# A change to a kernel

A Trainium2 kernel in raw Bass. Each change is traced through the code before it is run; then its result is given, and at the end why.

## The inputs

The reference program's inputs, by name, type and shape:

~~~text
x: float32 [3125, 160]
src: int32 [100000]
dst: int32 [100000]
edge_attr_3: float32 [100000, 3]
edge_attr_4: float32 [100000, 4]
edge_attr_64: float32 [100000, 64]
edge_attr_8: float32 [100000, 8]
node_vec1: float32 [3125, 1]
L0_gnn_Wsc0: float32 [64, 64]
L0_gnn_Wsc1: float32 [32, 32]
L0_gnn_Wl1_0: float32 [64, 64]
L0_gnn_Wl1_1: float32 [32, 32]
L0_gnn_Wfc1: float32 [8, 64]
L0_gnn_Wfc2: float32 [64, 64]
L0_gnn_Wfc3: float32 [64, 192]
L0_gnn_Wl2_s: float32 [96, 64]
L0_gnn_Wl2_v: float32 [96, 32]
L0_gnn_Wa: float32 [96, 1]
L1_gnn_W_skip0: float32 [64, 96]
L1_gnn_W_skip1: float32 [32, 32]
L1_gnn_W_nl0: float32 [64, 64]
L1_gnn_W_nl1: float32 [32, 32]
L1_gnn_W_fc1: float32 [64, 64]
L1_gnn_W_fc2: float32 [64, 224]
L1_gnn_W_out_s: float32 [96, 96]
L1_gnn_W_out_v: float32 [128, 32]
~~~

## The kernel

This version passes the check below. Parts that the changes do not touch are left out, as marked.

~~~python
from contextlib import ExitStack
import concourse.bass as bass
from concourse import mybir
from concourse.alu_op_type import AluOpType as ALU
F32 = mybir.dt.float32
I32 = mybir.dt.int32
ACT = mybir.ActivationFunctionType
AX = mybir.AxisListType
N, E = 3125, 100000
FT = 5
P = 128
NT = -(-N // P)
NP = NT * P
NC = NT // FT
assert NT % FT == 0
S, V = 64, 32
D = S + 3 * V
G = 4
NGRP = -(-E // (P * G))
NGRP += NGRP % 2
TILES = NGRP * G
# ... lines 22 to 35 stand in the diff
ROOT_AT = 10
CHUNK = (0, 32, 160)
WF2_PARTS = ((0, 0, 160, 32), (0, 32, 0, 64), (1, 0, 64, 96), (1, 96, 192, 32),
# ... lines 39 to 46 left out
def since(eng, sem, count):
    if not isinstance(count, int) or count > 0:
        eng.wait_ge(sem, count)
def settled(eng, sem, count, passed):
    since(eng, sem, count)
    if not isinstance(count, int):
        eng.sem_inc(passed, 1)
def steps(eng, total, body, first, unroll):
    first = min(-(-first // unroll) * unroll, total)
    last = max(first, total // unroll * unroll)
# ... lines 57 to 64 left out
def idle_matmuls(pe, bank, square, count, times=4):
    for _ in range(count):
        pe.matmul(bank, square, square.unsqueeze(1).to_broadcast([P, times, P]), start=True, stop=True)
def lagged(s, j, r, lag, unroll):
    return s - lag, j + (r - lag) // unroll, (r - lag) % unroll
def runs(u, total):
    return not isinstance(u, int) or 0 <= u < total
def gnn_kernel(nc, t, out):
    top = ExitStack()
    with top:
        def sb(ctx, name, shape, dt=F32):
            return ctx.enter_context(nc.sbuf_tensor(name, shape, dt))
        def pb(ctx, name, shape, dt=F32):
            return ctx.enter_context(nc.psum_tensor(name, shape, dt))
        def sem(ctx, name):
            return ctx.enter_context(nc.semaphore(name))
        src_f = sb(top, "src_f", [P, TILES])
        rel_f = sb(top, "rel_f", [P, TILES])
        dst_f = sb(top, "dst_f", [P, TILES])
        src_i = sb(top, "src_i", [P, TILES], I32)
        pad_off = sb(top, "pad_off", [P, TILES])
# ... lines 86 to 91 stand in the diff
        f1 = sb(top, "f1", [P, NT, D])
        xres = sb(top, "xres", [P, NT, D])
        a_col = sb(top, "a_col", [P, NT])
        a2_col = sb(top, "a2_col", [P, NT])
        win_ok = sb(top, "win_ok", [P, 1], I32)
        mv = sb(top, "mv", [P, NT, 2])
        rstd = sb(top, "rstd", [P, NT])
        ntmp = sb(top, "ntmp", [P, 2, NT])
        wf1 = sb(top, "wf1", [P, P])
        wf2 = sb(top, "wf2", [P, 3, P])
        ro_raw = sb(top, "ro_raw", [P, 3, 96])
        ro_s = sb(top, "ro_s", [P, 96])
        ro_v = sb(top, "ro_v", [P, 2, 96])
        passed = sem(top, "passed")
        passed_g = sem(top, "passed_g")
        def rows(dram, tile):
            return dram[bass.ds(tile * P, P), :]
# ... lines 109 to 123 stand in the diff
            ones = sb(c1, "ones", [P, P])
            ext = sb(c1, "ext", [P, 6])
            w_s = sb(c1, "w_s", [S, 2, S])
            w_v = sb(c1, "w_v", [96, 2, 96])
            w_s2 = sb(c1, "w_s2", [S, 2, S])
            w_v2 = sb(c1, "w_v2", [96, 2, 96])
            xt_s = sb(c1, "xt_s", [S, NP])
            xt_v = sb(c1, "xt_v", [96, NP])
            frow = sb(c1, "frow", [P, 2, FT, D])
            ps_n = [pb(c1, f"ps_n{i}", [P, 512]) for i in range(2)]
            ps_e = pb(c1, "ps_e", [P, 512])
            idx_in, tile_in, lane_ok = sem(c1, "idx_in"), sem(c1, "tile_in"), sem(c1, "lane_ok")
            dirs_in, dirs_ready, dirs_out, ones_out = (sem(c1, n) for n in ("dirs_in", "dirs_ready", "dirs_out", "ones_out"))
            dsq_done, droot_done = sem(c1, "dsq_done"), sem(c1, "droot_done")
            wn_zero, wn_in, wn_scaled = sem(c1, "wn_zero"), sem(c1, "wn_in"), sem(c1, "wn_scaled")
            x_in, a_in = sem(c1, "x_in"), sem(c1, "a_in")
            xt_in = sem(c1, "xt_in")
            f_out = [sem(c1, f"f_out{i}") for i in range(2)]
            consts = sem(c1, "consts")
            conv, ext_done, cnt_ps = sem(c1, "conv"), sem(c1, "ext_done"), sem(c1, "cnt_ps")
            n_ready, f_ready, res_ready = sem(c1, "n_ready"), sem(c1, "f_ready"), sem(c1, "res_ready")
            zeroed, dv = sem(c1, "zeroed"), sem(c1, "dv")
            block = c1.enter_context(nc.Block())
            @block.sync
            def _(sp):
                sp.dma_start(src_i[:, :], t["src_col"]).then_inc(idx_in, 16)
                sp.dma_start(dst_i[:, :], t["dst_col"]).then_inc(idx_in, 16)
                sp.dma_start(base_i[:, :], t["dst_first"][0:1, :].to_broadcast([P, NGRP])).then_inc(idx_in, 16)
                sp.dma_start(tile_i[:, :], t["tile_first"][0:1, :].to_broadcast([P, TILES])).then_inc(tile_in, 16)
                for k in range(G):
                    sp.dma_start(slot_i[32 * k:32 * k + 32, :],
                                 t["slot_first"][k:k + 1, :].to_broadcast([32, NGRP])).then_inc(tile_in, 16)
# ... lines 156 to 177 left out
            def _(pool):
                pool.memset(w_v[:, :, :], 0.0).then_inc(wn_zero, 1)
# ... lines 180 to 185 stand in the diff
                pool.wait_ge(consts, 2)
                pool.affine_select(out=ident[:, :], in_=ident[:, :], compare_op=ALU.not_equal, fill=1.0,
# ... lines 188 to 196 stand in the diff
                pe.wait_ge(xt_in, 32)
                for u in range(NT):
# ... lines 199 to 201 left out
                    parts = ps_n[r][:, 0:320].rearrange("p (k f) -> p k f", k=2)
                    here = slice(u * P, u * P + P)
                    pe.matmul(parts[:, :, 0:S], xt_s[:, here], w_s2[:, :, :], start=True, stop=True)
                    pe.matmul(parts[:, :, S:D], xt_v[:, here], w_v2[:, :, :], start=True, stop=True).then_inc(n_ready, 1)
# ... lines 206 to 209 left out
            def _(act):
# ... lines 211 to 214 left out
                act.activation(w_s2[:, :, :], w_s[:, :, :], ACT.Copy, scale=1.0 / 8.0).then_inc(wn_scaled, 1)
                act.activation(w_v2[:, :, :], w_v[:, :, :], ACT.Copy, scale=float(V) ** -0.5).then_inc(wn_scaled, 1)
                act.wait_ge(a_in, 16)
                for u in range(NT):
                    m, at = divmod(u, FT)
# ... lines 220 to 227 left out
                    act.activation(frow[:, m % 2, at, :], ps_n[u % 2][:, 0:D], ACT.Copy,
                                   scale=a_col[:, u:u + 1]).then_inc(f_ready, 1)
# ... lines 230 to 236 left out
            def _(dve):
                done = [0]
                def link(ins):
                    done[0] += 1
                    ins.then_inc(dv, 1)
                    dve.wait_ge(dv, done[0])
# ... lines 243 to 245 left out
                dve.tensor_copy(base_f[:, :], base_i[:, :]).then_inc(conv, 1)
                dve.wait_ge(conv, 3)
                link(dve.tensor_tensor(rel_f[:, :].rearrange("p (g k) -> p g k", k=G),
                                       dst_f[:, :].rearrange("p (g k) -> p g k", k=G),
                                       base_f[:, :].unsqueeze(2).to_broadcast([P, NGRP, G]), ALU.subtract))
                dve.wait_ge(a_in, 16)
                dve.tensor_tensor(a2_col[:, :], a_col[:, :], a_col[:, :], ALU.mult)
                link(dve.tensor_reduce(ext[:, 0:1], rel_f[:, :], AX.X, ALU.max))
                link(dve.tensor_reduce(ext[:, 1:2], rel_f[:, :], AX.X, ALU.min))
                link(dve.tensor_scalar(ext[:, 0:1], ext[:, 0:1], float(WIN), None, ALU.is_ge))
# ... lines 256 to 262 stand in the diff
                link(dve.tensor_reduce(ext[:, 4:5], tile_f[:, :], AX.X, ALU.min))
                link(dve.tensor_scalar(ext[:, 3:4], ext[:, 3:4], float(W8), None, ALU.is_ge))
# ... lines 265 to 274 stand in the diff
                    dve.wait_ge(dirs_in, 16 * ROW_PARTS[h][-1] + 16)
                    link(dve.tensor_tensor(sq, dirs[:, 0:n, 0, :], dirs[:, 0:n, 0, :], ALU.mult))
                    link(dve.tensor_tensor(tmp, dirs[:, 0:n, 1, :], dirs[:, 0:n, 1, :], ALU.mult))
                def row_sums(h):
                    n = len(ROW_PARTS[h])
                    sq, tmp = dirn[:, 0, 0:n, :], dirn[:, 1, 0:n, :]
                    link(dve.tensor_tensor(sq, sq, tmp, ALU.add))
                    link(dve.tensor_tensor(tmp, dirs[:, 0:n, 2, :], dirs[:, 0:n, 2, :], ALU.mult))
                    dve.tensor_tensor(sq, sq, tmp, ALU.add).then_inc(dsq_done, 1)
# ... lines 284 to 288 left out
                def row_newton(h):
                    n = len(ROW_PARTS[h])
                    inv, tmp = dirr[:, 0, 0:n, :], dirr[:, 1, 0:n, :]
# ... lines 292 to 300 left out
                for u in range(NT):
                    dve.wait_ge(f_ready, u + 1)
                    dve.scalar_tensor_tensor(xres[:, u, :], ps_n[u % 2][:, D:2 * D], a_col[:, u:u + 1], xres[:, u, :],
                                             ALU.mult, ALU.add).then_inc(res_ready, 1)
                    for h in range(2):
                        at = u - ROOT_AT - 9 * h
# ... lines 307 to 318 left out
        with ExitStack() as cs:
            r_raw = sb(cacc, "r_raw", [P, 5, 96])
            r_s = sb(cacc, "r_s", [P, 2, 65])
            r_v = sb(cacc, "r_v", [P, 4, 96])
            c2 = ExitStack()
            w1 = sb(c2, "w1", [16, P])
            w2 = sb(c2, "w2", [P, P])
            w3 = sb(c2, "w3", [P, 192])
            w3raw = ro_raw[:, 0:2, :].rearrange("p a b -> p (a b)")
            ea8 = sb(c2, "ea8", [16, 2, 256])
            y = f1[:, :, :].rearrange("p a b -> p (a b)")[:, 0:4 * TILES].rearrange("p (a c) -> p a c", c=4)
            h1 = sb(c2, "h1", [P, 2, 256])
# ... lines 331 to 346 stand in the diff
            rz, r_in, r_ok = sem(cs, "rz"), sem(cs, "r_in"), sem(cs, "r_ok")
            z_ok, tab_out, hot_out = sem(cs, "z_ok"), sem(cs, "tab_out"), sem(cs, "hot_out")
            ea8_in = [sem(cs, f"ea8_in{i}") for i in range(2)]
            gath = [sem(cs, f"gath{i}") for i in range(4)]
# ... lines 351 to 356 stand in the diff
            c3 = ExitStack()
            bst = sb(c3, "bst", [P, NT, 6])
# ... lines 359 to 361 left out
            attr_in, sq_done, root_done = sem(cs, "attr_in"), sem(cs, "sq_done"), sem(cs, "root_done")
            square_done = sem(cs, "square_done")
            wnz, wn_in2 = sem(cs, "wnz"), sem(cs, "wn_in2")
# ... lines 365 to 370 left out
            ps_r = [pb(c3, f"ps_r{i}", [P, 512]) for i in range(3)]
            ps_x = [pb(c3, f"ps_x{i}", [P, 4, P]) for i in range(2)]
            ps_y = [pb(c3, f"ps_y{i}", [P, 512]) for i in range(2)]
            ps_idle = pb(c3, "ps_idle", [P, 512])
            r_ready, al_done, xp_done, bs_done, mv_done = (sem(cs, n) for n in ("r_ready", "al_done", "xp_done", "bs_done", "mv_done"))
            ln_var, ln_root, x1_done = sem(cs, "ln_var"), sem(cs, "ln_root"), sem(cs, "x1_done")
            tr_done, xt2_done, y_ready, y_done = (sem(cs, n) for n in ("tr_done", "xt2_done", "y_ready", "y_done"))
            y_out = [sem(cs, f"y_out{i}") for i in range(2)]
# ... lines 379 to 385 stand in the diff
            c4 = ExitStack()
            ea64 = sb(c4, "ea64", [P, 2, 256])
            hid = sb(c4, "hid", [P, 2, 256])
            dst_bc = sb(c4, "dst_bc", [P, 2, P], I32)
            dir_bc = sb(c4, "dir_bc", [P, 2, P])
            src_bc = sb(c4, "src_bc", [P, 2, G, P], I32)
# ... lines 392 to 413 left out
            ea_in = [sem(cs, f"ea_in{i}") for i in range(2)]
            hot_in = [sem(cs, f"hot_in{i}") for i in range(2)]
            tabw_in = [sem(cs, f"tabw_in{i}") for i in range(2)]
            sb_in = [sem(cs, f"sb_in{i}") for i in range(2)]
            tab_in = [sem(cs, f"tab_in{i}") for i in range(NTAB)]
            hot4_done, x_ready, relu_done, w4_ready = (sem(cs, n) for n in ("hot4_done", "x_ready", "relu_done", "w4_ready"))
# ... lines 420 to 441 left out
            def _(sp):
                def load_hot(g, r):
                    since(sp, hot4_done, g - 1)
                    sp.dma_start(dst_bc[:, r, :], t["hot_dst"][bass.ds(g, 1), :, :].squeeze(0)).then_inc(hot_in[r], 16)
                    sp.dma_start(dir_bc[:, r, :], t["hot_dir"][bass.ds(g, 1), :, :].squeeze(0)).then_inc(hot_in[r], 16)
                def load_edges(g, r):
                    sp.dma_start(ea64[:, r, :], t["ea64"][bass.ds(g, 1), :, :].squeeze(0)).then_inc(ea_in[r], 16)
                def load_src(g, r):
                    since(sp, same_done, g - 1)
                    sp.dma_start(src_bc[:, r, :, :].rearrange("p k e -> p (k e)"),
                                 t["src_rows"][bass.ds(g, 1), :].to_broadcast([P, GE])).then_inc(sb_in[r], 16)
# ... lines 453 to 458 left out
                def load_ea8(u, r):
                    since(sp, h1_ready, u - 1)
                    sp.dma_start(ea8[:, r, :], t["ea8"][:, bass.ds(u * 256, 256)]).then_inc(ea8_in[r], 16)
                def load(u, j, r):
                    if r == 0:
                        for tab in t["tabs"]:
                            sp.dma_start(tab[bass.ds(j * ZROWS, ZROWS), :], zrow[:, :]).then_inc(tab_out, 16)
                        two = bass.ds(j * 2, 2)
                        sp.dma_start(t["hot_dst"][two, :, :].rearrange("g (k n) e -> (g k) n e", k=G),
                                     t["dst_rows"][two, :, :].rearrange("g k e -> (g k) e").unsqueeze(1)
                                     .to_broadcast([2 * G, 32, P])).then_inc(hot_out, 16)
                        sp.dma_start(t["hot_dir"][two, :, :].rearrange("g (k n c) e -> (g k) n (c e)", k=G, c=4),
                                     t["sh_rows"][bass.ds(j * 2 * G, 2 * G), :, :].rearrange("k c e -> k (c e)").unsqueeze(1)
                                     .to_broadcast([2 * G, W8, 4 * P])).then_inc(hot_out, 16)
                    if not isinstance(u, int) or u + 1 < NGRP:
# ... lines 474 to 476 left out
                split_steps(sp, NGRP, 0, load, 2, short=1)
                sp.wait_ge(rz, 2)
# ... lines 479 to 488 stand in the diff
                sp.drain().then_inc(joined, 1)
                sp.wait_ge(joined, 5 * 1)
# ... lines 491 to 494 left out
                for c in range(3):
                    q = slice(V * c, V * c + V)
# ... lines 497 to 499 left out
                for h in range(2):
                    q = slice(S * h, S * h + S)
                    sp.dma_start(wf1[q, q], t["L1_gnn_W_fc1"]).then_inc(w_in4, 16)
                    for c, at, lo, n in WF2_PARTS:
                        sp.dma_start(wf2[q, c, at:at + n], t["L1_gnn_W_fc2"][:, lo:lo + n]).then_inc(w_in4, 16)
# ... lines 505 to 509 left out
                sp.dma_start(ro_raw[0:S, 2, 0:V], wov[S:P, :]).then_inc(w_in4, 16)
                sp.dma_start(ro_raw[S:P, 2, V:2 * V], wov[S:P, :]).then_inc(w_in4, 16)
                for u in range(NT):
# ... lines 513 to 519 stand in the diff
                        load_src(0, 0)
                    sp.wait_ge(stage_done, u + 1)
                    sp.dma_start(t["feat"][u * P:u * P + P, :],
                                 fst[:, u % 3, :, :].rearrange("p c f -> p (c f)")).then_inc(feat_out[u % 3], 16)
                    if at == FT - 1:
                        sp.dma_start(tile_rows(t["tabs"][0], m), skrow[:, m % 2, :, :]).then_inc(y_out[m % 2], 16)
                sp.wait_ge(y_out[0], 16 * (-(-NC // 2)))
                sp.wait_ge(y_out[1], 16 * (NC // 2))
                for r in range(3):
                    sp.wait_ge(feat_out[r], 16 * len(range(r, NT, 3)))
                def first_rows(g):
                    _, rows = nc.values_load_multi_w_load_instructions(
# ... lines 532 to 572 left out
            def _(pool):
# ... lines 574 to 578 left out
                pool.iota(pos[:, :], pattern=[[1, WIN]], base=0, channel_multiplier=0,
                          allow_small_or_imprecise_dtypes=True).then_inc(pos_ok, 1)
                def gather(u, j, r):
# ... lines 582 to 586 left out
                    for k in range(G):
                        at = r % 4 * G + k
# ... lines 589 to 599 left out
                pool.iota(pidx[:, :], pattern=[[0, 1]], base=N, channel_multiplier=1,
                          allow_small_or_imprecise_dtypes=True).then_inc(pidx_ok, 1)
                pool.memset(fst[:, :, :, :], 0.0).then_inc(fst_zero, 1)
                pool.wait_ge(fst_zero, 1)
                for u in range(NT):
# ... lines 605 to 612 left out
                    for k in range(3):
# ... lines 614 to 616 left out
                        last = pool.tensor_scalar(fst[:, r, 1 + k, minus:minus + V], row[:, v_minus:v_minus + V],
# ... lines 618 to 621 left out
                pool.iota(lane[:, :], pattern=[[1, P]], base=0, channel_multiplier=0,
                          allow_small_or_imprecise_dtypes=True).then_inc(lane_ok4, 1)
# ... lines 624 to 640 left out
                def root5(m):
                    chunk = slice(m * FT, (m + 1) * FT)
                    first, var, scale, tmp = ntmp[:, 0, chunk], ntmp[:, 1, chunk], rstd[:, chunk], shift[:, chunk]
# ... lines 644 to 648 left out
                    link6(pool.tensor_tensor(scale, first, tmp, ALU.mult))
                    link6(pool.tensor_tensor(tmp, mv[:, chunk, 0], scale, ALU.mult))
# ... lines 651 to 653 left out
                for m in range(NC):
                    root5(m)
            @block.scalar
            def _(act):
# ... lines 658 to 668 stand in the diff
                                   scale=1.0 / 8.0).then_inc(g2_done, 1)
                    if r % 4 == 0 and runs(u + 4, NGRP):
                        since(act, prod_done, u - 8)
# ... lines 672 to 682 stand in the diff
                act.wait_ge(r_ok, 6)
                act.drain().then_inc(joined, 1)
                act.wait_ge(joined, 5 * 1)
                def out_rows(u):
                    m, at = divmod(u, FT)
                    act.wait_ge(y_ready, u + 1)
                    if at == 0 and m >= 2:
# ... lines 690 to 700 stand in the diff
                    act.activation(ntmp[:, 0, tiles], ntmp[:, 1, tiles], ACT.Sqrt).then_inc(ln_root, 1)
                act.wait_ge(attr_in, 16)
                for c, square in enumerate((nrm[:, 0, :], nrm[:, 1, :], rel_f[:, :])):
                    act.activation(square, sh[:, :, c], ACT.Square).then_inc(square_done, 1)
                root(0)
                for m in range(NC):
                    for u in range(m * FT, (m + 1) * FT):
# ... lines 708 to 710 left out
                        act.activation(xt2_v[:, u % 2, :], ps_x[u % 2][0:96, 1, :], ACT.Copy).then_inc(xt2_done, 1)
# ... lines 712 to 720 left out
                inv = 1.0 / 32.0
                act.activation(ro_s[0:V, :], ro_raw[0:V, 0, :], ACT.Copy, scale=inv * 3.0 ** -0.5).then_inc(ro_ok, 1)
                act.activation(ro_s[V:S, :], ro_raw[V:S, 0, :], ACT.Copy, scale=inv).then_inc(ro_ok, 1)
                act.activation(ro_s[S:P, :], ro_raw[S:P, 0, :], ACT.Copy, scale=inv).then_inc(ro_ok, 1)
                for k in range(2):
                    for q in range(4):
                        cross = q == 3 or (k == 1 and q == 1)
                        act.activation(ro_v[V * q:V * q + V, k, :], ro_raw[V * q:V * q + V, 1 + k, :], ACT.Copy,
                                       scale=inv * (2.0 ** -0.5 if cross else 1.0)).then_inc(ro_ok, 1)
# ... lines 730 to 739 left out
                def step(s, j, r):
# ... lines 741 to 744 left out
                    u, uj, ur = lagged(s, j, r, 1, 4)
                    if runs(u, NPAIR):
                        act.wait_ge(o_ready, u + 1)
                        since(act, d_ready, u - 1)
                        act.activation(msg[:, ur % 2, :, 0:96], ps_o[:, :, 0:96], ACT.Copy).then_inc(os_done, 1)
                    u, uj, ur = lagged(s, j, r, 2, 4)
                    if runs(u, NPAIR):
# ... lines 752 to 754 left out
                        act.activation(summed[:, ur, :, :], ps_d[:, :, 0:LW], ACT.Copy).then_inc(sum_done, 1)
# ... lines 756 to 761 left out
                def normalise(m):
                    act.wait_ge(shift_done, m + 1)
                    for u in range(m * FT, (m + 1) * FT):
                        act.activation(orow[:, u, :], orow[:, u, :], ACT.Identity, scale=rstd[:, u:u + 1],
                                       bias=shift[:, u:u + 1]).then_inc(on_done, 1)
                act.activation(shift[:, 0:1], rstd[:, 0:1], ACT.Sigmoid)
                for m in range(NC + 1):
                    if m < NC:
# ... lines 770 to 782 stand in the diff
                pe.wait_ge(w_in, 16 * 6)
                pe.wait_ge(w3_ok, 1)
# ... lines 785 to 792 left out
                def layer3(u, r):
                    pe.wait_ge(g2_done, u + 1)
                    since(pe, prod_done, u - 1)
                    for k in range(G):
                        h = S * (k // 2)
                        last = pe.matmul(ps_w[r][:, k, 0:192], h2[h:h + S, r, P * (k % 2):P * (k % 2) + P],
                                         w3[h:h + S, :], start=True, stop=True)
                    last.then_inc(w_ready, 1)
                def fast():
                    def step(s, j, r):
                        if runs(s, NGRP):
                            layer1(s, r, j)
                        u, _, ur = lagged(s, j, r, 3, 2)
                        if runs(u, NGRP):
                            if isinstance(u, int) and u == NGRP - 1:
# ... lines 808 to 820 stand in the diff
                        layer1(u, r, j)
# ... lines 822 to 830 stand in the diff
                    def update(u):
                        since(pe, xp_done, u - 2)
# ... lines 833 to 842 stand in the diff
                        since(pe, xt2_done, u - 1)
                        pe.transpose(ps_x[u % 2][0:S, 0, :], xres[:, u, 0:S], ident[:, :])
                        pe.transpose(ps_x[u % 2][0:96, 1, :], xres[:, u, S:D], ident[:, :]).then_inc(tr_done, 1)
                    def project(u):
# ... lines 847 to 851 left out
                        pe.matmul(ps_y[r][:, S:D], xt2_v[:, r, :], wn_v[:, 0, :], start=True, stop=True)
                        pe.matmul(ps_y[r][:, D + 96:D + OW], xt2_v[:, r, :], wn_v[:, 1, :], start=True,
# ... lines 854 to 860 stand in the diff
                        if m == 1:
                            pe.wait_ge(wn_in2, 16 * 8)
# ... lines 863 to 874 left out
                def second_layer(gather):
# ... lines 876 to 884 left out
                    def step(s, j, r):
# ... lines 886 to 888 left out
                        if runs(s, NPAIR):
                            pe.wait_ge(relu_done, j * 2 + r // 2 + 1)
                            since(pe, feat_done, s)
                            at = slice(P * (r % 2), P * (r % 2) + P)
                            for c in range(3):
                                for h in range(2):
                                    rows_h = slice(S * h, S * h + S)
                                    last = pe.matmul(ps_w4[:, h, P * c:P * c + P], wf2[rows_h, c, :],
# ... lines 897 to 900 left out
                        u, _, ur = lagged(s, j, r, 1, 4)
                        if runs(u, NPAIR):
                            pe.wait_ge(feat_done, u + 1)
                            since(pe, ov_done, u)
                            for k in range(2):
                                pe.matmul(ps_o[:, k, 0:96], prod[0:96, ur % 2, k, 0, :], ro_s[0:96, :], start=True, stop=True)
                                for c in range(2):
                                    last = pe.matmul(ps_o[:, k, 96 + 64 * c:192 + 64 * c], prod[:, ur % 2, k, 1 + c, :],
                                                     ro_v[:, c, :], start=True, stop=True)
                            last.then_inc(o_ready, 1)
                        u, uj, ur = lagged(s, j, r, 2, 4)
                        if runs(u, NPAIR):
# ... lines 913 to 915 left out
                            for k in range(2):
                                last = pe.matmul(ps_d[:, k, 0:LW], same[:, ur // 2, ur % 2 * 2 + k, :],
# ... lines 918 to 921 left out
                def window_gather(g, r, turn):
                    pe.wait_ge(tabw_in[r], 16 * G * (turn + 1))
                    pe.wait_ge(hot4_done, g + 1)
                    for c in range(3):
                        for k in range(G):
                            rows_k = slice(32 * k, 32 * k + 32)
                            last = pe.matmul(ps_x4[:, k, P * c:P * c + P], tabw[rows_k, r, CHUNK[c]:CHUNK[c] + P], hot[rows_k, r, :], start=True, stop=True)
                    last.then_inc(x_ready, 1)
                def sweep_gather(g, r, turn):
                    for k in range(G):
# ... lines 932 to 941 left out
                        for c in range(3):
                            last = pe.transpose(ps_x4[:, k, P * c:P * c + P], gfeat[:, c, :], ident[:, :])
# ... lines 944 to 967 left out
                for m in range(NC):
# ... lines 969 to 971 left out
                    for n, part in enumerate((tsum[:, m % 2, :, :], tabs[:, m % RING5, 2, :, :], tabs[:, m % RING5, 3, :, :])):
                        if n == 1:
                            pe.wait_ge(tin_b[m], 32)
                        for h in range(2):
                            last = pe.matmul(ps_so[m % 2][:, h, :, :], ident[:, :], part[:, :, 96 * h:96 * h + 96],
                                             start=n == 0, stop=n == 2)
                    last.then_inc(so_ready, 1)
            @block.vector
# ... lines 980 to 1017 stand in the diff
                            base = dve.value_load(base_i[0:1, bass.ds(u, 1)], min_val=0, max_val=N)
# ... lines 1019 to 1037 stand in the diff
                    def link(ins):
                        done[0] += 1
                        ins.then_inc(ch, 1)
                        dve.wait_ge(ch, done[0])
                    dve.wait_ge(pidx_ok, 1)
                    link(dve.tensor_scalar(pad_off[:, :], src_f[:, :], -1.0, pidx[:, :], ALU.mult, ALU.add))
                    def updated(u):
                        here, ps = xres[:, u, :], ps_r[u % 3]
# ... lines 1046 to 1050 left out
                        dve.scalar_tensor_tensor(here[:, S:D], ps[:, 65:161], alpha[:, u:u + 1], here[:, S:D],
                                                 ALU.mult, ALU.add).then_inc(xp_done, 1)
                        dve.wait_ge(xp_done, u + 1)
                        dve.bn_stats(bst[:, u, :], here).then_inc(bs_done, 1)
                    def squares():
                        dve.wait_ge(square_done, 3)
                        link(dve.tensor_tensor(nrm[:, 0, :], nrm[:, 0, :], nrm[:, 1, :], ALU.add))
                        dve.tensor_tensor(nrm[:, 0, :], nrm[:, 0, :], rel_f[:, :], ALU.add).then_inc(sq_done, 1)
# ... lines 1059 to 1069 left out
                    parts = (squares, inverse, newton, directions)
# ... lines 1071 to 1087 left out
                def second_layer(sweep):
# ... lines 1089 to 1121 left out
                    def step(s, j, r):
# ... lines 1123 to 1131 left out
                        u, _, ur = lagged(s, j, r, 1, 4)
                        if runs(u, NPAIR):
                            finish(u, ur)
                        u, _, ur = lagged(s, j, r, 2, 4)
# ... lines 1136 to 1233 left out
def layer_norm_scale(dve, link, ntmp, rstd, root_ready, tiles, turn):
    root, var, scale = ntmp[:, 0, tiles], ntmp[:, 1, tiles], rstd[:, tiles]
# ... lines 1236 to 1241 left out
def split_steps(eng, units, lag, body, unroll=2, short=0):
    first = -(-(lag + 2) // unroll) * unroll
    last = max(first, (units - short) // unroll * unroll)
# ... lines 1245 to 1266 left out
    src, dst = pad(arr["src"], EP, N), pad(arr["dst"], EP, N)
# ... lines 1268 to 1299 left out
~~~

## The check

Each version is built for the chip and then run in the instruction-level simulator with its race detector on. The run must end, and the outputs must be finite and agree with the reference within bounds. A version can fail by a data race, a semaphore race, a deadlock, NaN or inf, wrong values, a read of memory that it has not written, or a refusal by the build. The simulator fills memory that was never written with NaN and refuses most reads of bytes that still belong to an earlier tile.

## Change 1, to the kernel above

~~~diff
--- before.py
+++ after.py
@@ -22,14 +22,15 @@
 EP = TILES * P
 GE = G * P
 WIN = 24
-SWEEP = -(-(N + 1) // WIN)
-ACCW = max(NP, N + WIN, SWEEP * WIN)
+W8 = 8
+SWEEP = -(-(N + 1) // W8)
+ACCW = max(NP, N + WIN, SWEEP * W8 + WIN)
+FEAT = 320
 NTAB = 4
 ZROWS = -(-(N + P) // (NGRP // 2))
 TROWS = NGRP // 2 * ZROWS
 OW = 96 + 96
 GW = S + 5 * V
-W8 = 8
 FW = 288
 LW = OW + 1
 ROW_PARTS = (range(0, 4), range(4, 7))
@@ -86,6 +87,9 @@
         base_i = sb(top, "base_i", [P, NGRP], I32)
         tile_i = sb(top, "tile_i", [P, TILES], I32)
         slot_f = sb(top, "slot_f", [P, NGRP])
+        slot_rel = sb(top, "slot_rel", [P, NGRP])
+        lane_f = sb(top, "lane_f", [P, 1])
+        pos4 = sb(top, "pos4", [P, 4, WIN])
         rank_i = sb(top, "rank_i", [P, 2], I32)
         sh = sb(top, "sh", [P, TILES, 3])
         ident = sb(top, "ident", [P, P])
@@ -109,15 +113,18 @@
         def tile_rows(dram, m):
             return dram[m * FT * P:(m + 1) * FT * P, :].rearrange("(a p) f -> p a f", p=P)
         cacc = ExitStack()
-        acc_a = sb(cacc, "acc_a", [P, 4, ACCW])
-        acc_b = sb(cacc, "acc_b", [96, 1, ACCW])
-        acc_c = sb(cacc, "acc_c", [96, 3, ACCW])
+        acc_a = sb(cacc, "acc_a", [P, 3, ACCW])
+        acc_b = sb(cacc, "acc_b", [P, 1, ACCW])
         with ExitStack() as c1:
             base_f = sb(c1, "base_f", [P, NGRP])
             dst_i = sb(c1, "dst_i", [P, TILES], I32)
             slot_i = sb(c1, "slot_i", [P, NGRP], I32)
             lane_i = sb(c1, "lane_i", [P, 1], I32)
-            lane_f = sb(c1, "lane_f", [P, 1])
+            cidx_i = sb(c1, "cidx_i", [P, 1], I32)
+            cidx_f = sb(c1, "cidx_f", [P, 1])
+            quad = sb(c1, "quad", [P, 4])
+            mask4 = sb(c1, "mask4", [P, 4])
+            posw = sb(c1, "posw", [P, WIN])
             tile_f, spare = pad_off, f1[:, :, :].rearrange("p a b -> p (a b)")
             dirs = spare[0:RP, 0:12 * P].rearrange("p (a c e) -> p a c e", a=4, c=3)
             dirn, dirr = (spare[0:RP, at * P:at * P + 8 * P].rearrange("p (k a e) -> p k a e", k=2, a=4) for at in (12, 20))
@@ -180,6 +187,10 @@
                 pool.memset(ones[:, :], 1.0).then_inc(consts, 1)
                 pool.memset(ident[:, :], 0.0).then_inc(consts, 1)
                 pool.iota(lane_i[:, :], pattern=[[0, 1]], base=0, channel_multiplier=1).then_inc(lane_ok, 1)
+                pool.iota(quad[:, :], pattern=[[1, 4]], base=0, channel_multiplier=0,
+                          allow_small_or_imprecise_dtypes=True).then_inc(lane_ok, 1)
+                pool.iota(posw[:, :], pattern=[[1, WIN]], base=P, channel_multiplier=0,
+                          allow_small_or_imprecise_dtypes=True).then_inc(lane_ok, 1)
                 for k in range(2):
                     pool.iota(rank_i[:, k:k + 1], pattern=[[0, 1]], base=(191 + k) << 23,
                               channel_multiplier=-(1 << 23)).then_inc(lane_ok, 1)
@@ -188,9 +199,8 @@
                                    base=0, pattern=[[-1, P]], channel_multiplier=1).then_inc(consts, 1)
                 pool.memset(acc_a[:, :, :], 0.0).then_inc(zeroed, 1)
                 pool.memset(acc_b[:, :, :], 0.0).then_inc(zeroed, 1)
-                pool.memset(acc_c[:, :, :], 0.0).then_inc(zeroed, 1)
                 pool.wait_ge(consts, 3)
-                pool.wait_ge(zeroed, 3)
+                pool.wait_ge(zeroed, 2)
             @block.tensor
             def _(pe):
                 pe.wait_ge(wn_scaled, 2)
@@ -256,7 +266,7 @@
                 link(dve.tensor_scalar(ext[:, 1:2], ext[:, 1:2], 0.0, None, ALU.is_lt))
                 link(dve.tensor_tensor(ext[:, 2:3], ext[:, 0:1], ext[:, 1:2], ALU.add))
                 dve.wait_ge(tile_in, 16 * (1 + G))
-                dve.wait_ge(lane_ok, 3)
+                dve.wait_ge(lane_ok, 5)
                 link(dve.tensor_copy(tile_f[:, :], tile_i[:, :]))
                 link(dve.tensor_tensor(tile_f[:, :], dst_f[:, :], tile_f[:, :], ALU.subtract))
                 link(dve.tensor_reduce(ext[:, 3:4], tile_f[:, :], AX.X, ALU.max))
@@ -265,10 +275,17 @@
                 link(dve.tensor_scalar(ext[:, 4:5], ext[:, 4:5], 0.0, None, ALU.is_lt))
                 link(dve.tensor_tensor(ext[:, 3:4], ext[:, 3:4], ext[:, 4:5], ALU.add))
                 dve.tensor_tensor(ext[:, 2:3], ext[:, 2:3], ext[:, 3:4], ALU.add).then_inc(ext_done, 1)
+                link(dve.tensor_scalar(cidx_i[:, :], lane_i[:, :], 3, None, ALU.bitwise_and))
+                link(dve.tensor_copy(cidx_f[:, :], cidx_i[:, :]))
+                link(dve.tensor_scalar(mask4[:, :], quad[:, :], cidx_f[:, 0:1], None, ALU.is_equal))
+                link(dve.tensor_tensor(pos4[:, :, :], posw[:, :].unsqueeze(1).to_broadcast([P, 4, WIN]),
+                                       mask4[:, :].unsqueeze(2).to_broadcast([P, 4, WIN]), ALU.mult))
+                link(dve.tensor_scalar(pos4[:, :, :], pos4[:, :, :], -float(P), None, ALU.add))
                 link(dve.tensor_scalar(lane_i[:, :], lane_i[:, :], 2, W8 - 1, ALU.logical_shift_right, ALU.bitwise_and))
                 link(dve.tensor_copy(lane_f[:, :], lane_i[:, :]))
                 link(dve.tensor_copy(slot_f[:, :], slot_i[:, :]))
                 link(dve.tensor_scalar(slot_f[:, :], slot_f[:, :], lane_f[:, 0:1], None, ALU.add))
+                dve.tensor_tensor(slot_rel[:, :], slot_f[:, :], base_f[:, :], ALU.subtract)
                 def row_squares(h):
                     n = len(ROW_PARTS[h])
                     sq, tmp = dirn[:, 0, 0:n, :], dirn[:, 1, 0:n, :]
@@ -331,16 +348,19 @@
             h2 = sb(c2, "h2", [P, 2, 256])
             gat = sb(c2, "gat", [P, 4, G, D])
             pos = sb(c2, "pos", [P, WIN])
-            ohot = sb(c2, "ohot", [P, G, WIN])
-            sel = sb(c2, "sel", [P, 2, G, 4, WIN])
-            ta = sb(c2, "ta", [P, 2, G, 2, S])
-            tb = sb(c2, "tb", [P, 2, G, 3, V])
-            tc = sb(c2, "tc", [P, 2, G, 3, V])
+            ohot = sb(c2, "ohot", [P, G, W8])
+            sel = sb(c2, "sel", [P, 2, G, W8, 4])
+            place = sb(c2, "place", [P, 2, 4, WIN])
+            feats = sb(c2, "feats", [P, 2, G, FEAT])
+            parts = sb(c2, "parts", [P, 2, FEAT])
+            gparts = sb(c2, "gparts", [P, FEAT])
             dcur = sb(c2, "dcur", [P, G])
             ps_h1w, ps_h2w = (pb(c2, n, [P, 512]) for n in ("ps_h1", "ps_h2"))
             ps_h1, ps_h2 = ps_h1w[:, 0:256], ps_h2w[:, 0:256]
             ps_w = [pb(c2, f"ps_w{i}", [P, G, 256]) for i in range(2)]
-            ps_g = [pb(c2, f"ps_g{i}", [P, 512]) for i in range(2)]
+            ps_p = pb(c2, "ps_p", [P, 512])
+            ps_gw = pb(c2, "ps_g", [P, 2, 256])
+            ps_g = [ps_gw[:, i, :] for i in range(2)]
             w_in, w_zero, w3_ok, y_in = sem(cs, "w_in"), sem(cs, "w_zero"), sem(cs, "w3_ok"), sem(cs, "y_in")
             pos_ok = sem(cs, "pos_ok")
             zrow = r_v[0:ZROWS, 0:2, :].rearrange("p a b -> p (a b)")
@@ -351,6 +371,8 @@
             h1_ready, g1_done, h2_ready, g2_done = (sem(cs, n) for n in ("h1_ready", "g1_done", "h2_ready", "g2_done"))
             w_ready, hot_done, sel_ready = (sem(cs, n) for n in ("w_ready", "hot_done", "sel_ready"))
             prod_done, agg_done, acc_done, cur_done = (sem(cs, n) for n in ("prod_done", "agg_done", "acc_done", "cur_done"))
+            part_ready, part_done, place_ready = (sem(cs, n) for n in ("part_ready", "part_done", "place_ready"))
+            gpart_ready, gpart_done = sem(cs, "gpart_ready"), sem(cs, "gpart_done")
             gidx = sb(c2, "gidx", [P, 4, 4 * G], I32)
             gidx_done = sem(cs, "gidx_done")
             c2.close()
@@ -379,7 +401,6 @@
             stage_done, fst_zero, lane_ok4 = (sem(cs, n) for n in ("stage_done", "fst_zero", "lane_ok4"))
             feat_out = [sem(cs, f"feat_out{i}") for i in range(3)]
             wz, w_in4, ro_ok = sem(cs, "wz"), sem(cs, "w_in4"), sem(cs, "ro_ok")
-            diag_done = sem(cs, "diag_done")
             pidx_ok, ch = sem(cs, "pidx_ok"), sem(cs, "ch")
             c3.close()
             cacc.close()
@@ -479,10 +500,10 @@
                 sp.dma_start(r_raw[0:S, 0, 0:S], t["L0_gnn_Wl2_s"][0:S, :]).then_inc(r_in, 16)
                 sp.dma_start(r_raw[0:S, 0, S:S + 1], t["L0_gnn_Wa"][0:S, :]).then_inc(r_in, 16)
                 sp.dma_start(r_raw[S:P, 3, 0:V], t["L0_gnn_Wl2_v"][0:S, :]).then_inc(r_in, 16)
+                sp.dma_start(r_raw[96:P, 1, 0:S], t["L0_gnn_Wl2_s"][S:96, :]).then_inc(r_in, 16)
+                sp.dma_start(r_raw[96:P, 1, S:S + 1], t["L0_gnn_Wa"][S:96, :]).then_inc(r_in, 16)
                 for c in range(3):
                     q = slice(V * c, V * c + V)
-                    sp.dma_start(r_raw[q, 1, 0:S], t["L0_gnn_Wl2_s"][S:96, :]).then_inc(r_in, 16)
-                    sp.dma_start(r_raw[q, 1, S:S + 1], t["L0_gnn_Wa"][S:96, :]).then_inc(r_in, 16)
                     sp.dma_start(r_raw[q, 2, V * c:V * c + V], t["L0_gnn_Wl2_v"][S:96, :]).then_inc(r_in, 16)
                 sp.wait_ge(hot_out, 16 * NGRP)
                 sp.wait_ge(tab_out, 16 * NTAB * (NGRP // 2))
@@ -513,7 +534,6 @@
                     m, at = divmod(u, FT)
                     if u == AHEAD:
                         sp.wait_ge(r_ready, NT)
-                        sp.wait_ge(diag_done, 2 * NC)
                         load_hot(0, 0)
                         load_hot(1, 1)
                         load_edges(0, 0)
@@ -658,11 +678,18 @@
                 act.activation(gidx[:, 0, :], src_i[:, 0:4 * G], ACT.Copy).then_inc(gidx_done, 1)
                 act.wait_ge(w_in, 16 * 6)
                 act.activation(w3[:, :], w3raw[:, :], ACT.Copy, scale=1.0 / 8.0).then_inc(w3_ok, 1)
+                def collect(u, r):
+                    act.wait_ge(part_ready, u + 1)
+                    since(act, agg_done, u - 1)
+                    act.activation(parts[:, r % 2, :], ps_p[:, 0:FEAT], ACT.Copy).then_inc(part_done, 1)
                 def gelus(u, j, r):
                     act.wait_ge(h1_ready, u + 1)
                     since(act, h2_ready, u - 1)
                     act.activation(h1[:, r % 2, :], ps_h1[:, :], ACT.Gelu_apprx_tanh,
                                    scale=8.0 ** -0.5).then_inc(g1_done, 1)
+                    v, _, vr = lagged(u, j, r, 3, 16)
+                    if runs(v, NGRP):
+                        collect(v, vr)
                     act.wait_ge(h2_ready, u + 1)
                     since(act, w_ready, u - 1)
                     act.activation(h2[:, r % 2, :], ps_h2[:, :], ACT.Gelu_apprx_tanh,
@@ -672,11 +699,13 @@
                         act.activation(gidx[:, (r // 4 + 1) % 4, :], src_i[:, bass.ds(u * G + 4 * G, 4 * G)],
                                        ACT.Copy).then_inc(gidx_done, 1)
                 steps(act, NGRP, gelus, 16, 16)
-                act.wait_ge(r_in, 16 * 12)
+                for u in range(NGRP - 3, NGRP):
+                    collect(u, u)
+                act.wait_ge(r_in, 16 * 8)
                 act.wait_ge(tab_out, 16 * NTAB * (NGRP // 2))
                 inv = 3072.0 ** -0.5
                 act.activation(r_s[0:S, 0, :], r_raw[0:S, 0, 0:65], ACT.Copy, scale=inv).then_inc(r_ok, 1)
-                act.activation(r_s[0:96, 1, :], r_raw[0:96, 1, 0:65], ACT.Copy, scale=inv * 3.0 ** -0.5).then_inc(r_ok, 1)
+                act.activation(r_s[96:P, 1, :], r_raw[96:P, 1, 0:65], ACT.Copy, scale=inv * 3.0 ** -0.5).then_inc(r_ok, 1)
                 for c in range(3):
                     act.activation(r_v[S:P, 1 + c, V * c:V * c + V], r_raw[S:P, 3, 0:V], ACT.Copy, scale=inv).then_inc(r_ok, 1)
                 act.activation(r_v[0:96, 0, :], r_raw[0:96, 2, :], ACT.Copy, scale=inv).then_inc(r_ok, 1)
@@ -690,11 +719,6 @@
                         act.wait_ge(y_out[m % 2], 16 * (m // 2))
                     act.activation(f1[:, u, 0:D], ps_y[u % 2][:, 0:D], ACT.Copy)
                     act.activation(skrow[:, m % 2, at, :], ps_y[u % 2][:, D:D + OW], ACT.Copy).then_inc(y_done, 1)
-                for m in range(NC):
-                    cols = slice(m * FT * P, (m + 1) * FT * P)
-                    for c in range(1, 3):
-                        q = slice(V * c, V * c + V)
-                        act.activation(acc_c[q, 0, cols], acc_c[q, c, cols], ACT.Copy).then_inc(diag_done, 1)
                 def root(m):
                     tiles = slice(m * FT, (m + 1) * FT)
                     act.wait_ge(ln_var, m + 1)
@@ -770,13 +794,22 @@
                         gate(m)
                     if m:
                         normalise(m - 1)
-            def window_sums(pe, r, ready):
-                for n, (lhs, hi, lo, up) in enumerate(((ta, P, 0, 4), (tb, 96, 0, 1), (tc, 96, 1, 4))):
-                    for k in range(G):
-                        last = pe.matmul(ps_g[r][0:hi, (n * 4 + lo) * WIN:(n * 4 + up) * WIN],
-                                         lhs[:, r, k, :, :].rearrange("p a b -> p (a b)"),
-                                         sel[:, r, k, lo:up, :].rearrange("p a b -> p (a b)"),
-                                         start=k == 0, stop=k == G - 1)
+            def tile_sums(pe, r, ready):
+                for k in range(G):
+                    last = pe.matmul(ps_p[32 * k:32 * k + 32, 0:FEAT], sel[:, r, k, :, :].rearrange("p w c -> p (w c)"),
+                                     feats[:, r, k, :], start=True, stop=True)
+                last.then_inc(ready, 1)
+            def window_sums(pe, part, at, r, ready):
+                v0, v1 = 2 * S, 2 * S + 96
+                for c in range(3):
+                    pe.matmul(ps_g[r][V * c:V * c + V, 72:96], part[:, v0 + V * c:v0 + V * c + V], at[:, 0, :],
+                              start=True, stop=True)
+                for c in range(3):
+                    pe.matmul(ps_g[r][96:P, 72:96], part[:, v1 + V * c:v1 + V * c + V], at[:, 1 + c, :],
+                              start=c == 0, stop=c == 2)
+                for h in range(2):
+                    last = pe.matmul(ps_g[r][S * h:S * h + S, 0:72], part[:, S * h:S * h + S],
+                                     at[:, h:h + 3, :].rearrange("p c w -> p (c w)"), start=True, stop=True)
                 last.then_inc(ready, 1)
             @block.tensor
             def _(pe):
@@ -808,13 +841,18 @@
                                 idle_matmuls(pe, ps_h1w[:, :], ident[:, :], 4)
                             pe.wait_ge(sel_ready, u + 1)
                             pe.wait_ge(prod_done, u + 1)
-                            since(pe, acc_done, u - 1)
-                            window_sums(pe, ur, agg_done)
+                            since(pe, part_done, u)
+                            tile_sums(pe, ur, part_ready)
                         if runs(s, NGRP):
                             layer2(s, r)
-                        u, _, ur = lagged(s, j, r, 1, 2)
+                        v, _, vr = lagged(s, j, r, 1, 2)
+                        if runs(v, NGRP):
+                            layer3(v, vr)
                         if runs(u, NGRP):
-                            layer3(u, ur)
+                            pe.wait_ge(part_done, u + 1)
+                            pe.wait_ge(place_ready, u + 1)
+                            since(pe, acc_done, u - 1)
+                            window_sums(pe, parts[:, ur, :], place[:, ur, :, :], ur, agg_done)
                     split_steps(pe, NGRP, 3, step)
                 def general():
                     def step(u, j, r):
@@ -822,9 +860,15 @@
                         layer2(u, r)
                         layer3(u, r)
                         settled(pe, prod_done, u + 1, passed)
+                        since(pe, part_done, u)
+                        pe.sem_inc(part_ready, 1)
+                        pe.wait_ge(part_done, u + 1)
+                        pe.wait_ge(place_ready, 1)
                         with pe.Fori(0, SWEEP) as n:
                             pe.wait_ge(sel_ready, u * SWEEP + n + 1)
-                            window_sums(pe, r, agg_done)
+                            tile_sums(pe, r, gpart_ready)
+                            settled(pe, gpart_done, u * SWEEP + n + 1, passed)
+                            window_sums(pe, gparts[:, :], place[:, 0, :, :], r, agg_done)
                             settled(pe, acc_done, u * SWEEP + n + 1, passed)
                     steps(pe, NGRP, step, 4, 2)
                 def nodes():
@@ -833,10 +877,10 @@
                         here = slice(u * P, u * P + P)
                         to_s, to_v = ps_r[u % 3][:, 0:65], ps_r[u % 3][:, 65:161]
                         pe.matmul(to_s, acc_a[:, 0, here], r_s[:, 0, :], start=True, stop=False)
-                        pe.matmul(to_s, acc_c[:, 0, here], r_s[0:96, 1, :], start=False, stop=True)
-                        pe.matmul(to_v, acc_b[:, 0, here], r_v[0:96, 0, :], start=True, stop=False)
+                        pe.matmul(to_s, acc_b[:, 0, here], r_s[:, 1, :], start=False, stop=True)
+                        pe.matmul(to_v, acc_b[:, 0, here], r_v[:, 0, :], start=True, stop=False)
                         for c in range(3):
-                            last = pe.matmul(to_v, acc_a[:, 1 + c, here], r_v[:, 1 + c, :], start=False, stop=c == 2)
+                            last = pe.matmul(to_v, acc_a[:, c, here], r_v[:, 1 + c, :], start=False, stop=c == 2)
                         last.then_inc(r_ready, 1)
                     def turn(u):
                         pe.wait_ge(x1_done, u + 1)
@@ -854,7 +898,6 @@
                                   stop=True).then_inc(y_ready, 1)
                     for m in range(NC + 1):
                         if m < NC:
-                            pe.wait_ge(diag_done, 2 * (m + 1))
                             for u in range(m * FT, (m + 1) * FT):
                                 update(u)
                                 idle_matmuls(pe, ps_idle[:, 0:256], ident[:, :], 1, 2)
@@ -980,38 +1023,40 @@
             def _(dve):
                 dve.wait_ge(pos_ok, 1)
                 dve.wait_ge(y_in, 16)
-                def select(u, r, rel, hot_count):
-                    since(dve, sel_ready, hot_count - 1)
-                    dve.tensor_tensor(ohot[:, :, :], pos[:, :].unsqueeze(1).to_broadcast([P, G, WIN]),
-                                      rel.unsqueeze(2).to_broadcast([P, G, WIN]), ALU.is_equal).then_inc(hot_done, 1)
-                    dve.wait_ge(hot_done, hot_count)
-                    dve.tensor_tensor(sel[:, r, :, :, :], ohot[:, :, :].unsqueeze(2).to_broadcast([P, G, 4, WIN]),
-                                      y[:, bass.ds(u * G, G), :].unsqueeze(3).to_broadcast([P, G, 4, WIN]),
+                def select(u, r, rel, count):
+                    since(dve, sel_ready, count - 1)
+                    dve.tensor_tensor(ohot[:, :, :], pos[:, 0:W8].unsqueeze(1).to_broadcast([P, G, W8]),
+                                      rel.unsqueeze(2).to_broadcast([P, G, W8]), ALU.is_equal).then_inc(hot_done, 1)
+                    dve.wait_ge(hot_done, count)
+                    dve.tensor_tensor(sel[:, r, :, :, :], ohot[:, :, :].unsqueeze(3).to_broadcast([P, G, W8, 4]),
+                                      y[:, bass.ds(u * G, G), :].unsqueeze(2).to_broadcast([P, G, W8, 4]),
                                       ALU.mult).then_inc(sel_ready, 1)
+                def positions(r, slot):
+                    dve.tensor_scalar(place[:, r, :, :], pos4[:, :, :], slot, None, ALU.is_equal).then_inc(place_ready, 1)
                 def products(u, j, r):
                     dve.wait_ge(w_ready, u + 1)
                     dve.wait_ge(gath[r], 16 * G * (j + 1))
                     h = r % 2
-                    dve.tensor_tensor(ta[:, h, :, :, :], ps_w[h][:, :, 0:2 * S].rearrange("p k (a s) -> p k a s", a=2),
+                    dve.tensor_tensor(feats[:, h, :, 0:2 * S].rearrange("p k (a s) -> p k a s", a=2),
+                                      ps_w[h][:, :, 0:2 * S].rearrange("p k (a s) -> p k a s", a=2),
                                       gat[:, r, :, 0:S].unsqueeze(2).to_broadcast([P, G, 2, S]), ALU.mult)
                     gv = gat[:, r, :, S:D].rearrange("p k (c u) -> p k c u", c=3)
-                    for dst, at in ((tb, 2 * S), (tc, 2 * S + V)):
-                        last = dve.tensor_tensor(dst[:, h, :, :, :],
+                    for to, at in ((2 * S, 2 * S), (2 * S + 96, 2 * S + V)):
+                        last = dve.tensor_tensor(feats[:, h, :, to:to + 96].rearrange("p k (c u) -> p k c u", c=3),
                                                  ps_w[h][:, :, at:at + V].unsqueeze(2).to_broadcast([P, G, 3, V]),
                                                  gv, ALU.mult)
                     last.then_inc(prod_done, 1)
                 def add_window(r, base):
-                    for acc, hi, at, n in ((acc_a, P, 0, 4), (acc_b, 96, 4 * WIN, 1), (acc_c, 96, 9 * WIN, 3)):
+                    for acc, at, n in ((acc_a, 0, 3), (acc_b, 72, 1)):
                         part = acc[:, :, bass.ds(base, WIN)]
                         last = dve.tensor_tensor(part, part,
-                                                 ps_g[r][0:hi, at:at + n * WIN].rearrange("p (c w) -> p c w", c=n),
-                                                 ALU.add)
+                                                 ps_g[r][:, at:at + n * WIN].rearrange("p (c w) -> p c w", c=n), ALU.add)
                     last.then_inc(acc_done, 1)
                 def fast():
                     def step(s, j, r):
                         if runs(s, NGRP):
-                            since(dve, agg_done, s - 1)
-                            select(s, r % 2, rel_f[:, bass.ds(s * G, G)], s + 1)
+                            since(dve, part_ready, s - 1)
+                            select(s, r % 2, pad_off[:, bass.ds(s * G, G)], s + 1)
                             products(s, j, r)
                         u, _, ur = lagged(s, j, r, 2, 4)
                         if runs(u, NGRP):
@@ -1019,19 +1064,25 @@
                             dve.wait_ge(agg_done, u + 1)
                             since(dve, acc_done, u)
                             add_window(ur % 2, base)
+                        if runs(s, NGRP):
+                            positions(r % 2, slot_rel[:, bass.ds(s, 1)])
                     split_steps(dve, NGRP, 2, step, 4)
                 def general():
+                    positions(0, lane_f[:, 0:1])
                     def step(u, j, r):
                         since(dve, acc_done, u * SWEEP)
                         products(u, j, r)
                         settled(dve, cur_done, u * (SWEEP + 1), passed)
                         dve.tensor_copy(dcur[:, :], dst_f[:, bass.ds(u * G, G)]).then_inc(cur_done, 1)
+                        dve.wait_ge(part_done, u + 1)
                         with dve.Fori(0, SWEEP) as n:
                             dve.wait_ge(cur_done, u * (SWEEP + 1) + n + 1)
                             select(u, r % 2, dcur[:, :], u * SWEEP + n + 1)
+                            settled(dve, gpart_ready, u * SWEEP + n + 1, passed)
+                            dve.tensor_copy(gparts[:, :], ps_p[:, 0:FEAT]).then_inc(gpart_done, 1)
                             dve.wait_ge(agg_done, u * SWEEP + n + 1)
-                            add_window(r % 2, n * WIN)
-                            dve.tensor_scalar(dcur[:, :], dcur[:, :], float(-WIN), None, ALU.add).then_inc(cur_done, 1)
+                            add_window(r % 2, n * W8)
+                            dve.tensor_scalar(dcur[:, :], dcur[:, :], float(-W8), None, ALU.add).then_inc(cur_done, 1)
                     steps(dve, NGRP, step, 4, 4)
                 def nodes():
                     done = [0]
~~~

### Trace

1. Hunks in order.
- Constants: SWEEP by W8, ACCW, FEAT=320.
- New top tensors slot_rel, lane_f, pos4.
- acc_a [P,3], acc_b [P,1], acc_c removed; cidx, quad, mask4, posw added.
- Pool: two iotas on lane_ok; zeroed 2.
- DVE: lane_ok 5; pos4, slot_rel built.
- c2: ohot, sel reshaped; place, feats, parts, gparts; ps_p; ps_g[0], ps_g[1] become halves of ps_gw [P,2,256].
- Five new semaphores; diag_done, its waits and copies removed.
- r_raw[96:P,1] loads; ACT collect; r_in 8; r_s[96:P,1].
- PE tile_sums, window_sums, fast, general, update.
- DVE select, positions, products, add_window, fast, general.

2. Constants. NT=25, NP=3200, NGRP=196. SWEEP=391, ACCW=max(3200,3149,3152)=3200, unchanged. The accumulators fall from 8 to 4 rows of 12800 bytes, so SBUF shrinks. The last general window ends at 390·8+24=3144, inside 3200.

3. Counts. lane_ok: 1+2+2=5, waited at 5. zeroed: two memsets, waited at 2. r_in: 5+3=8 DMAs, waited at 128; before it was 3+9=12. r_ok stays 1+1+3+1=6. These agree.

4. New first-block values. cidx=p&3 is taken before lane_i is overwritten, under link. pos4[p,c,w] = (128+w)·mask − 128, which is w where c==p&3 and −128 elsewhere. slot_rel reads slot_f after a link and has no increment; it is read in a later block. pad_off is tile_f, dst minus tile_first, checked in [0,8) through ext. `link(dve.tensor_scalar(pad_off...` in nodes overwrites it after the edge phase on the same engine. Nothing is read unwritten here.

5. PSUM banks in c2. ps_h1, ps_h2: 2 banks. ps_w: 4·256·4=4096 bytes, 2 banks each, 4. ps_p: 1. ps_gw: 2·256·4=2048 bytes, 1. Total 8, which fits. But ps_g[0] is bytes 0–1023 and ps_g[1] bytes 1024–2047 of one bank, where earlier each had a bank of its own.

6. Arithmetic. tile_sums puts tile k on partitions 32k+4w+c: sum over edges of ohot·y_c·feats, 320 columns, within one bank. place[p,c,w] is 1 where c==p&3 and w==slot_rel[p], with slot_f=slot_first[k]+((p>>2)&7), matching 4w+c. Columns 72:96: partitions 0:96 get v0 with y0, partitions 96:128 get the sum of v1_c with y_{1+c}, the former diagonal. Columns 0:72: partitions 0:64 get y0..y2, 64:128 get y1..y3. update reads acc_a[:,c] with r_v[:,1+c], whose rows S:P are filled, so y_{1+c} of the second half is chosen. r_s[:,1] rows 0:96 and r_v[:,0] rows 96:P must be zero; the memsets are left out, so this is not settled here. The accumulating group in quadrant 3 finishes before the h=1 start clears bits, and clearing leaves data. Every column 0:96 on all partitions is written.

7. ps_p. PE: `since(pe, part_done, u)` before tile_sums(u); ACT: `act.wait_ge(part_ready, u + 1)` before the copy. For u=5, PE waits for copy 4 to complete, and ACT copy 5 waits for part_ready 6. Writer and reader alternate.

8. parts, sel, feats, place. collect(u) waits agg_done ≥ u−1, so window_sums(u−2), reader of the slot, is done; PE waits part_done u+1. DVE step s waits part_ready ≥ s−1, so tile_sums(s−2) has released sel and feats. positions(s) overwrites place slot s%2 after `dve.wait_ge(agg_done, u + 1)` with u=s−2, which is s−1: window_sums(s−2) is complete. For s=0,1 the slots are fresh. PE waits place_ready u+1. Each is covered by a quoted wait.

9. Deadlock in fast? PE step s: layer1(s), tile_sums(s−3), layer2(s), layer3(s−1), window_sums(s−3). ACT step s: g1(s), collect(s−3), g2(s). collect(s−3) needs part_ready s−2, issued by PE before layer2(s), and agg_done s−4 from PE step s−2 or earlier. DVE step s needs part_ready s−1 (PE step s+1), w_ready s+1 (layer3(s), PE step s+1), agg_done s−1 (window_sums(s−2), PE step s+1). PE step s+1 needs prod_done s−1 and place_ready s−1 (DVE step s−2) and acc_done s−3 (add_window(s−4), DVE step s−2). All point backwards. Tail: gelus collects 0..192, the loop collects 193..195; PE steps 196..198 supply them. No cycle is visible.

10. Does anything keep PE's write of ps_g[u%2] apart from DVE's read of ps_g[(u−1)%2]? The PE waits before window_sums(u) are `pe.wait_ge(part_done, u + 1)`, `pe.wait_ge(place_ready, u + 1)`, `since(pe, acc_done, u - 1)`.
- acc_done ≥ u−1 means add_window(u−2) is done, which protects the same half only.
- place_ready ≥ u+1 comes from positions(u) in DVE step u, which follows add_window(u−2) in that step; add_window(u−1) lies in DVE step u+1.
- part_done u+1 depends on tile_sums(u), which needs prod_done u+1, DVE step u again.
DVE's add_window(u−1) waits agg_done ≥ u and acc_done ≥ u−1, nothing of window_sums(u).

11. With numbers. u=1: PE step 4 writes ps_g[1] with acc_done ≥ 0, no wait at all, and place_ready 2 from DVE step 1. DVE step 2 runs add_window(0), reading ps_g[0][:, 0:72] and [:, 72:96] on all 128 partitions, after agg_done 1. Neither waits for the other. u=100: PE waits acc_done 99 while add_window(99) raises it to 100; the same gap. u=195: PE step 198 against add_window(194) in DVE step 196. The Trainium skill, "PSUM — Partial Sum Buffer", states that a TensorE write and a VectorE read on one bank and quadrant collide even at disjoint columns, and that guarding must go by bank, not address. window_sums writes all four quadrants of this bank. With separate banks the lag of two was sound; with one bank it leaves an unordered pair on every trip from u=1.

12. Second effect. The start=True matmuls into ps_g[1] clear written-bits over the whole bank, but ps_g[0] has no open group at that time, so values are unharmed by this.

13. general path. PE stands in for tile_sums with `pe.sem_inc(part_ready, 1)`, so collect copies ps_p; at u=0 ps_p has not been written under that name. Later trips are ordered by `dve.wait_ge(part_done, u + 1)` and the settled waits, and acc_done is waited each sweep, so no bank overlap arises. The branch on win_ok is left out; this path runs only when windows fail the ext checks, and its first fault would be the unwritten read.

14. Removed diag_done. The waits guarded the acc_c copies only. update(0) now follows the joined barrier, printed for sync and ACT; the sync queue keeps `sp.wait_ge(r_ready, NT)` before reusing accumulator space.

15. Weighing. Counts, space and operands hold; no deadlock appears. On the fast path the bank shared by ps_g[0] and ps_g[1] is written by PE and read by DVE with no ordering, from u=1 on and on every trip. The unwritten ps_p read is confined to the fallback path, and the zero rows of step 6 would show only later. The forecast is a data race, a PSUM bank conflict on ps_gw.

Verdict before the run: it fails with a data race (chance of passing: 17 in 100).

### Result

The version failed with a data race.

~~~text
PsumBankConflict: PSUM bank conflict (core 0): PE WRITE(ps_g) and the earlier DVE READ(ps_g) both use PSUM bank 7, partitions 0-31, and nothing orders them: the earlier instruction is DVE instruction #95 and engine PE is only synchronized with DVE instructions through #88.
Prior Instruction I-5993 : DVE TensorTensor out=[dt.float32@acc_b_set:R[DVE_tmp_5994][[3200, 128], [1, 24]]] in=[dt.float32@acc_b_set:R[DVE_tmp_5994][[3200, 128], [1, 24]], dt.float32@ps_g_set+72:[[512, 128], [1, 24]]] op=AluOpType.add  update:S[acc_done]++1
Current Instruction I-3046 :  PE Matmult wait:S[place_ready]>=2 out=[dt.float32@ps_g_set+328:[[512, 32], [1, 24]]] in=[dt.float32@place_set+96:[[192, 128], [1, 24]], dt.float32@parts_set+448:[[640, 128], [1, 32]]] start_tensor_calc=True stop_tensor_calc=True tile_size=(128, 32) tile_position=(0, 0) 
~~~

## Trying a fix

Steps 5, 10 and 11 found this fault: bank 7 is ps_gw; PE I-3046 writes column 328 while DVE #95, add_window(0), reads column 72. place_ready>=2 reaches only #88. All eight banks are taken, so PE must wait for add_window(u-1), acc_done u; general already waits each sweep.

~~~diff
--- before.py
+++ after.py
@@ -852,5 +852,5 @@
                             pe.wait_ge(part_done, u + 1)
                             pe.wait_ge(place_ready, u + 1)
-                            since(pe, acc_done, u - 1)
+                            since(pe, acc_done, u)
                             window_sums(pe, parts[:, ur, :], place[:, ur, :, :], ur, agg_done)
                     split_steps(pe, NGRP, 3, step)
~~~

Before window_sums(u), add_window(u-1) has now finished, and add_window(u) waits for agg_done u+1, so PE and DVE alternate on the bank. No cycle is added: add_window(u-1) is in DVE step u+1, whose part_ready, w_ready and agg_done come from PE step u+2, before PE step u+3. The left-out memsets of r_s and the unwritten ps_p read in general remain the main risks. Chance of passing: 80 in 100.

The patched version passed the check.

The pass confirms that no two instructions of the run meet unordered on the shared bank; the patched version was not run on a chip. The patch cures the fault and gives up the overlap of `window_sums(u)` with `add_window(u-1)`. It does not confirm `general`: the "unwritten ps_p read" named as a risk is not reached there, because PE at u=0 blocks first on `pe.wait_ge(part_done, u + 1)`. That wait is another place to mend.

## Why change 1 failed

The Trainium skill, "PSUM — Partial Sum Buffer", gives the rule: a TensorE write and a VectorE read on one bank and quadrant collide even at disjoint columns. Before the change each `ps_g[i]` had its own `[P, 512]` bank, so `since(pe, acc_done, u - 1)` was enough. A chip is harmed too when the two overlap in time: that page reports error status 1004 and wrong reads.

The trace in hindsight. Steps 5, 10 and 11 decided it; the u=1 pair of step 11 is the reported one.

Step 13 is false at "its first fault would be the unwritten read", and step 15 repeats the point. In `general`, PE at u=0 stops on `pe.wait_ge(part_done, u + 1)`. The copy that raises it, `collect(0)`, comes in `gelus` at u=3, behind `h1_ready` 4, which needs `layer1(3)`. PE cannot reach that, so the path hangs first. The increment of `h1_ready` in `layer1` stands in left-out lines. The patched version keeps this; its pass shows that the check did not run the path to its end.

Step 6 left the zero rows of `r_s` and `r_v` open on left-out memsets; the simulator pass shows no wrong values from them. Steps 13 and 14 rested on the left-out branch and barrier lines.

To carry over. When two PSUM buffers that alternated between TensorE and VectorE or ScalarE are packed into one 2 KiB bank, recount the waits by bank and 32-partition quadrant: where the two share a quadrant, the write of trip u and the read of trip u−1 must be ordered too, not only the write of trip u and the read of trip u−2.
